# A change to a kernel

A Trainium2 kernel in raw Bass. Each change is traced through the code before it is run; then its result is given, and at the end why.

## The inputs

From the reference program:

~~~python
kernel_name = 'mk_seq_preln_d1_jaxref_r8_8492e7'
~~~

The reference program's inputs, by name, type and shape:

~~~text
L0_attn_x: float32 [2, 1024, 128]
L0_attn_h_filter: float32 [4, 128]
L0_attn_g_filter: float32 [4, 128]
L0_attn_h_synth: float32 [4, 128]
L0_attn_g_synth: float32 [4, 128]
L0_attn_norm_gamma: float32 [128]
L0_attn_norm_beta: float32 [128]
L0_ffn_gate_w: float32 [16, 128]
L0_ffn_up_w: float32 [16, 512, 128]
L0_ffn_up_b: float32 [16, 512]
L0_ffn_gw: float32 [16, 512, 128]
L0_ffn_gb: float32 [16, 512]
L0_ffn_down_w: float32 [16, 128, 512]
L0_ffn_down_b: float32 [16, 128]
L0_ffn_sh_gate_w: float32 [256, 128]
L0_ffn_sh_up_w: float32 [256, 128]
L0_ffn_sh_down_w: float32 [128, 256]
~~~

## The kernel

This version passes the check below. Parts that the changes do not touch are left out, as marked.

~~~python
from contextlib import ExitStack
import concourse.bass as bass
from concourse import mybir
ALU = mybir.AluOpType
ACT = mybir.ActivationFunctionType
AX = mybir.AxisListType
F32 = mybir.dt.float32
F16 = mybir.dt.float16
BF16 = mybir.dt.bfloat16
I32 = mybir.dt.int32
U32 = mybir.dt.uint32
U16 = mybir.dt.uint16
P = 128
LN_EPS = 1e-5
ATTN_EPS = 1e-6
HEAD = 8
def wavelet_attention_moe(nc, x, packed, weights, shared, down_b, out):
    NB, SEQ, C = x.shape
    TOK = NB * SEQ
    E, _, KINDS, FT, _ = weights.shape
    SHT = shared.shape[1] // KINDS
    CAP = -(-TOK * 2 // E)
    BLK = TOK // 256
    BPB = BLK // NB
    NT = TOK // P
    N1, N2 = SEQ // 2, SEQ // 4
    ROW = C + E
    GBUF = 6
    CH = CAP // P
    BITS = 30
    LOW = 14
    HI = 16
    h_rows = nc.dram_tensor("h_rows", [TOK, ROW], F32)
    ctx = ExitStack()
    with ctx:
        ctx.enter_context(nc.allow_low_precision(reason="exact integers"))
        def sb(name, shape, dt=F32):
            return ctx.enter_context(nc.sbuf_tensor(name, shape, dt))
        def sem(name):
            return ctx.enter_context(nc.semaphore(name))
        bank = [ctx.enter_context(nc.psum_tensor(f"bank{i}", [P, 512], F32)) for i in range(8)]
        ident = sb("ident", [P, P])
        same8 = sb("same8", [P, P])
        same8_bf = sb("same8_bf", [P, P], BF16)
        earlier = sb("earlier", [P, P], BF16)
# ... lines 46 to 49 left out
        consts = sb("consts", [P, packed.shape[1]])
        taps = consts[:, 0:16]
        gate_wT = consts[:, 16:32]
        biasT = consts[:, 32:160].rearrange("p (k j e) -> p k j e", k=2, j=FT)
        gamma_bc = consts[:, 160:160 + C]
        beta_bc = consts[:, 160 + C:160 + 2 * C]
        kvz = sb("kvz", [P, NB, C + C // HEAD])
        rden = sb("rden", [P, NB, N2 // P, C // HEAD])
        attn_tok = sb("attn_tok", [P, NB, N2 // P, C])
        comb = sb("comb", [P, 2, 3])
        diag = sb("diag", [P, 14, P])
        sh_wT = sb("sh_wT", [P, 6, P])
        x_tok = sb("x_tok", [P, NT, C])
        x1 = sb("x1", [P, NT, C])
        hrow = sb("hrow", [P, NT, ROW])
        hT = sb("hT", [P, NT, P])
        wT = sb("wT", [P, E, KINDS, FT, P])
        area = sb("area", [P, 2048 + 4 * 514 + 2 * 516 + 2 * 514 * 2 + 4 * 258])
        at = [0]
        def carve(n, base=None):
            if base is not None:
                at[0] = base
            a = area[:, at[0]:at[0] + n]
            at[0] += n
            return a
# ... lines 75 to 82 left out
        one_lo = carve(2048).bitcast(F16).rearrange("p (n b e) -> p n b e", b=HI, e=8)
        sel = carve(5 * 256).rearrange("p (k n) -> p k n", k=5)
        key = carve(3 * 128).bitcast(U16).rearrange("p (k n) -> p k n", k=3)
        bits = carve(512).bitcast(I32).rearrange("p (k n) -> p k n", k=2)
# ... lines 87 to 102 left out
        SGB = 1024 // CAP
        sgate_e = sgate[:, :, :].rearrange("p t n -> p (t n)").rearrange("p (s n) -> p s n", n=CAP)
        UP_BANKS = [bank[i] for i in (0, 1, 2, 6, 7)]
        def up_bank(q):
            return UP_BANKS[q % len(UP_BANKS)]
# ... lines 108 to 110 left out
        rstd = sb("rstd", [P, NT])
# ... lines 112 to 131 left out
        s_rstd = sem("s_rstd")
        s_const = sem("s_const")
        s_shift = sem("s_shift")
        s_pad = sem("s_pad")
        s_xnv = sem("s_xnv")
# ... lines 137 to 142 left out
        s_kT = sem("s_kT")
        s_attn = sem("s_attn")
        s_attnT = sem("s_attnT")
        s_apv = sem("s_apv")
        s_apa = sem("s_apa")
        s_up2h = sem("s_up2h")
        s_up2 = sem("s_up2")
        s_r1v = sem("s_r1v")
        s_r1a = sem("s_r1a")
        s_stats = sem("s_stats")
        s_aff = sem("s_aff")
        s_x1b = sem("s_x1b")
        s_hnv = sem("s_hnv")
        s_hna = sem("s_hna")
        s_xnT = sem("s_xnT")
        s_xp = sem("s_xp")
        s_l1 = sem("s_l1")
        s_l2 = sem("s_l2")
        s_exp = sem("s_exp")
        s_q = sem("s_q")
        s_qvT = sem("s_qvT")
        s_kv = sem("s_kv")
        s_kvm = sem("s_kvm")
        s_nd = sem("s_nd")
        s_up1 = sem("s_up1")
        s_t = sem("s_t")
        s_hTp = sem("s_hTp")
        s_hT = sem("s_hT")
        s_logit = sem("s_logit")
        s_score = sem("s_score")
        s_scT = sem("s_scT")
        s_hrow = sem("s_hrow")
# ... lines 175 to 211 left out
        PHASE = ((1, 0), (0, 1), (1, 1), (0, 2))
        TAPS = (((0, 0), (1, 1), (2, 2)), ((3, 1), (4, 2)))
        def tap_sum(f, k):
            return (taps[:, 8 + 4 * f:9 + 4 * f], comb[:, f, 2:3], taps[:, 11 + 4 * f:12 + 4 * f],
                    comb[:, f, 0:1], comb[:, f, 1:2])[k]
        NORMS = [("x", 0), ("x", 1), ("t", 0), ("t", 1), ("x1", 0), ("t", 2), ("x1", 1), ("t", 3), ("x1", 2), ("x1", 3)]
        def norm_no(kind, g):
            return NORMS.index((kind, g)) + 1
        def norm_tiles_of(n):
            kind, g = NORMS[n - 1]
            return tiles(g) if kind == "x" else group(g)
        LAST = NT // 4 - 1
        def group(g):
            return slice(4 * g, 4 * g + 4)
        def psum_t(i):
            return bank[i // 4][:, (i % 4) * P:(i % 4 + 1) * P]
        def tiles(b):
            return slice(b * NT // NB, (b + 1) * NT // NB)
        ROUNDS = [b for b in range(BITS - LOW - 2, -1, -2)] + [b for b in range(LOW - 2, -1, -2)]
        PERIOD = 5
        block = ctx.enter_context(nc.Block())
        @block.sync
        def _(sp):
            def load_x(b):
                sp.dma_start(x_tok[:, tiles(b), :].rearrange("p (k r) c -> p k (r c)", r=2),
                             x_v[:, b * BPB:(b + 1) * BPB, :]).then_inc(s_x[b], 16)
            load_x(0)
            sp.dma_start(consts[:, :], packed).then_inc(s_const, 16)
            load_x(1)
            sp.dma_start(sh_wT[:, :, :], shared).then_inc(s_shw, 16)
            for e in range(E):
                sp.dma_start(wT[:, e, :, :, :], weights[e]).then_inc(s_wT[e], 16)
            for b in range(NB):
                sp.wait_ge(s_hna, 2 * (b + 1))
                if b == NB - 1:
                    sp.wait_ge(s_hnv, 1)
                sp.wait_ge(s_hrow, 1)
                sp.dma_start(h_v[:, b * BPB:(b + 1) * BPB, :],
                             hrow[:, tiles(b), :].rearrange("p (k r) c -> p k (r c)", r=2)).then_inc(s_hstore, 16)
            sp.dma_start(down_b_bc[:, :, :].rearrange("p e c -> p (e c)"),
                         down_b.rearrange("e c -> (e c)").partition_broadcast(P)).then_inc(s_db_in, 16)
            for n in range(NT // 4):
                sp.wait_ge(s_base, n + 1)
                sp.dma_start(out_v[:, 2 * n:2 * n + 2, :],
                             x1[:, 4 * n:4 * n + 4, :].rearrange("p (k r) c -> p k (r c)", r=2)).then_inc(s_store, 16)
            sp.wait_ge(s_hstore, 16 * NB)
            sp.wait_ge(s_store, 16 * (NT // 4))
            sp.wait_ge(s_scat, 16 * CH * E)
        @block.gpsimd
        def _(pool):
            step = [0]
            def link(ins):
                step[0] += 1
                ins.then_inc(s_pool, 1)
                pool.wait_ge(s_pool, step[0])
            link(pool.memset(ident[:, :], 0.0))
            pool.affine_select(out=ident[:, :], in_=ident[:, :], compare_op=ALU.not_equal, fill=1.0, base=0,
                               pattern=[[-1, P]], channel_multiplier=1).then_inc(s_ident, 1)
            pool.memset(half_pow[:, :], -0.5)
# ... lines 271 to 289 left out
            link(pool.affine_select(out=sel_lo[:, :], in_=sel_lo[:, :], compare_op=ALU.is_ge, fill=0.0, base=7,
                                    pattern=[[-1, P]], channel_multiplier=8))
            pool.iota(token_no[:, :], pattern=[[1, 2], [256, BLK], [0, E]], base=0, channel_multiplier=2,
                      allow_small_or_imprecise_dtypes=True).then_inc(s_masks, 1)
            def norm_scale(n):
                w = norm_tiles_of(n)
                pool.wait_ge(s_stats, n)
                pool.tensor_tensor(rstd[:, w], var_eps[:, w], half_pow[:, w], ALU.pow).then_inc(s_rstd, 1)
            norm_scale(1)
            norm_scale(2)
            pool.wait_ge(s_const, 16)
            pool.wait_ge(s_xp, 4)
            acc, part = h1p[:, 1, 1:N1 + 1], sgate[:, 0, :]
            for k, (r, o) in enumerate(PHASE):
                dst = part if k else acc
                link(pool.tensor_tensor(dst, xp[:, r, 1, o:o + N1], taps[:, 4 + k:5 + k].to_broadcast([P, N1]), ALU.mult))
                if k:
                    ins = pool.tensor_tensor(acc, acc, part, ALU.add)
                    if k < 3:
                        link(ins)
            ins.then_inc(s_h1p, 1)
            pool.wait_ge(s_xnv, NB)
            pool.wait_ge(s_xna, NB)
            pool.tensor_tensor(x_tok[:, :, :], x_tok[:, :, :],
                               beta_bc.unsqueeze(1).to_broadcast([P, NT, C]), ALU.add).then_inc(s_xb, 1)
            for n in range(3, len(NORMS) + 1):
                norm_scale(n)
            def shared_add(n):
                pool.wait_ge(s_shdn, n + 1)
                x1_n = x1[:, group(n), :].rearrange("p i c -> p (i c)")
                pool.tensor_tensor(x1_n, sh_down[:, :], x1_n, ALU.add).then_inc(s_base, 1)
            pool.wait_ge(s_hna, LAST + 1)
            pool.wait_ge(s_hnv, 1)
            for n in range(LAST + 1):
                for t in range(SHT):
                    pool.wait_ge(s_shsil, SHT * n + t + 1)
                    pool.wait_ge(s_shupe, SHT * n + t + 1)
                    if n >= 2:
                        pool.wait_ge(s_shout, n - 1)
                    pool.tensor_tensor(sh_hid[:, n % 2, t, :], sh_up[:, t, :], sgate[:, t, :], ALU.mult).then_inc(s_shhid, 1)
                if n:
                    shared_add(n - 1)
            def gather(e):
                g, k = divmod(e, 8)
                if e % 8 == 0:
                    pool.wait_ge(s_rows, g + 1)
                if e >= GBUF:
                    pool.wait_ge(s_eo, CH * (e - GBUF + 1))
                for c in range(CH):
                    pool.indirect_dma_start(out=gath[:, e % GBUF, c, :], out_offset=None, in_=h_rows[:, :],
                                            in_offset=bass.IndirectOffsetOnAxis(ap=rows[:, g, c, k:k + 1], axis=0),
                                            ).then_inc(s_gath[e % GBUF], 16)
            def scatter(e):
                g, k = divmod(e, 8)
                if e == 0:
                    pool.wait_ge(s_store, 16 * (NT // 4))
                else:
                    pool.wait_ge(s_scat, 16 * CH * e)
                for c in range(CH):
                    pool.wait_ge(s_eo, CH * e + c + 1)
                    pool.indirect_dma_start(out=out_rows, in_=eo[:, e % 2, c, :], in_offset=None,
                                            out_offset=bass.IndirectOffsetOnAxis(ap=rows[:, g, c, k:k + 1], axis=0),
                                            compute_op=ALU.add).then_inc(s_scat, 16)
            pool.wait_ge(s_hstore, 16 * NB)
            for e in range(GBUF - 1):
                gather(e)
                if e == 3:
                    shared_add(LAST)
            for e in range(E):
                if e + GBUF - 1 < E:
                    gather(e + GBUF - 1)
                scatter(e)
        def weigh(act, e):
            act.wait_ge(s_eb, e + 1)
            for c in range(CH):
                act.activation(eo[:, e % 2, c, :], eo[:, e % 2, c, :], ACT.Copy,
                               scale=gath[:, e % GBUF, c, C + e:C + e + 1]).then_inc(s_eo, 1)
        @block.scalar
        def _(act):
            def diagonals(first, scales):
                for k, scale in enumerate(scales):
                    last = act.activation(diag[:, first + k, :], ident[:, :], ACT.Copy, scale=scale)
                last.then_inc(s_diag, 1)
            def norm_tiles(those, dst, src):
                for i in those:
                    last = act.activation(dst(i), src(i), ACT.Identity, bias=shift[:, i:i + 1],
                                          scale=rstd[:, i:i + 1])
                return last
            def norm_x(b):
                act.wait_ge(s_shift, b + 1)
                norm_tiles(range(8 * b + 1, 8 * b + 8, 2), lambda i: xn_tok[:, i, :],
                           lambda i: x_tok[:, i, :]).then_inc(s_xna, 1)
            def keep_xp(b, r):
                act.wait_ge(s_xnT, 2 * b + r + 1)
                act.copy(xp[:, r, b, 1:N1 + 1], bank[2 * b + r][:, :]).then_inc(s_xp, 1)
            act.wait_ge(s_ident, 1)
            act.wait_ge(s_const, 16)
            diagonals(0, [taps[:, 4 + k:5 + k] for k in range(4)])
            norm_x(0)
            act.wait_ge(s_pad, 1)
            keep_xp(0, 0)
            keep_xp(0, 1)
            norm_x(1)
            keep_xp(1, 0)
            keep_xp(1, 1)
            act.wait_ge(s_comb, 1)
            diagonals(9, [tap_sum(1, k) for k in range(5)])
            diagonals(4, [tap_sum(0, k) for k in range(5)])
            act.wait_ge(s_h1, 1)
            act.copy(h1p[:, 0, 1:N1 + 1], bank[4][:, :]).then_inc(s_h1a, 1)
            act.wait_ge(s_l2, 1)
            act.activation(expf[:, :], l2f[:, :], ACT.Exp).then_inc(s_exp, 1)
            act.wait_ge(s_qvT, 1)
            act.copy(vT[:, :], bank[6][:, :]).then_inc(s_vT, 1)
            act.wait_ge(s_qvT, 2)
            act.copy(kT[:, :], bank[7][:, :]).then_inc(s_kT, 1)
            act.wait_ge(s_attnT, 2)
            act.copy(ap_[:, 1, 1:N2 + 1], bank[7][:, 0:N2]).then_inc(s_apa, 1)
            for b in range(NB):
                act.wait_ge(s_up2, b + 1)
                act.copy(r1p[:, b, 2:N1 + 2:2], bank[5 + b][:, 0:N2]).then_inc(s_r1a, 1)
            def normalise_sum(g):
                act.wait_ge(s_shift, norm_no("t", g))
                norm_tiles(range(4 * g, 4 * g + 4), lambda i: x1[:, i, :], psum_t).then_inc(s_aff, 1)
            def features(g):
                act.wait_ge(s_shift, norm_no("x1", g))
                norm_tiles(range(4 * g, 4 * g + (2 if g == LAST else 4)), lambda i: hrow[:, i, 0:C],
                           lambda i: x1[:, i, :]).then_inc(s_hna, 1)
            def keep_hT(g):
                act.wait_ge(s_hTp, g + 1)
                act.copy(hT[:, group(g), :].rearrange("p i t -> p (i t)"), bank[6 + g % 2][:, :]).then_inc(s_hT, 1)
            normalise_sum(0)
            normalise_sum(1)
            for g in range(LAST + 1):
                if g + 2 <= LAST:
                    normalise_sum(g + 2)
                features(g)
                if g:
                    keep_hT(g - 1)
            keep_hT(LAST)
            act.wait_ge(s_logit, 1)
            act.activation(sel[:, 0, :], bank[4][:, 0:256], ACT.Sigmoid).then_inc(s_score, 1)
            act.wait_ge(s_score, 1)
            act.copy(hrow[:, :, C:ROW].rearrange("p (k r) e -> p k r e", r=2),
                     sel[:, 0, :].rearrange("p (r e k) -> p k r e", r=2, e=E)).then_inc(s_hrow, 1)
            def keep_down(n):
                act.wait_ge(s_shout, n + 1)
                if n:
                    act.wait_ge(s_base, n)
                act.copy(sh_down[:, :], bank[4][:, :]).then_inc(s_shdn, 1)
            for n in range(LAST + 1):
                for t in range(SHT):
                    if n:
                        act.wait_ge(s_shhid, SHT * (n - 1) + t + 1)
                    act.wait_ge(s_shg, SHT * n + t + 1)
                    act.activation(sgate[:, t, :], bank[t][:, :], ACT.Silu).then_inc(s_shsil, 1)
                    act.wait_ge(s_shu, SHT * n + t + 1)
                    act.copy(sh_up[:, t, :], bank[2 + t][:, :]).then_inc(s_shupe, 1)
                if n:
                    keep_down(n - 1)
            keep_down(LAST)
            for q in range(E * FT):
                e, j = divmod(q, FT)
                act.wait_ge(s_gu, q + 1)
                if q >= SGB:
# ... lines 455 to 461 left out
        def _(dve):
            step = [0]
            def link(ins):
                step[0] += 1
                ins.then_inc(s_dve, 1)
                dve.wait_ge(s_dve, step[0])
            def row_stats(n, src):
                w = norm_tiles_of(n)
                for i in range(w.start, w.stop):
                    last = dve.bn_stats(stats[:, i, :], src(i))
                link(last)
                for i in range(w.start, w.stop):
                    last = dve.bn_aggr(mean_var[:, i, :], stats[:, i, :])
                link(last)
                dve.tensor_scalar(var_eps[:, w], mean_var[:, w, 1], LN_EPS, None, ALU.add).then_inc(s_stats, 1)
            def norm_shift(n):
                w = norm_tiles_of(n)
                dve.wait_ge(s_rstd, n)
                dve.scalar_tensor_tensor(shift[:, w], mean_var[:, w, 0], -1.0, rstd[:, w], ALU.mult, ALU.mult).then_inc(s_shift, 1)
            def norm_tiles(those, dst, src):
                for i in those:
                    last = dve.tensor_scalar(dst(i), src(i), rstd[:, i:i + 1], shift[:, i:i + 1], ALU.mult, ALU.add)
                return last
            dve.wait_ge(s_ident, 1)
            dve.tensor_reduce(pick[:, :], ident[:, :].rearrange("p (a e) -> p e a", e=8), AX.X, ALU.add)
            tok = lambda i: x_tok[:, i, :]
            dve.wait_ge(s_x[0], 16)
            row_stats(1, tok)
            dve.wait_ge(s_const, 16)
            syn = taps[:, 8:16].rearrange("p (f k) -> p f k", f=2)
            dve.tensor_tensor(comb[:, :, 0:1], syn[:, :, 0:1], syn[:, :, 1:2], ALU.add)
            dve.tensor_tensor(comb[:, :, 1:2], syn[:, :, 2:3], syn[:, :, 3:4], ALU.add)
            dve.tensor_tensor(comb[:, :, 2:3], syn[:, :, 1:2], syn[:, :, 2:3], ALU.add).then_inc(s_comb, 1)
            dve.wait_ge(s_x[1], 16)
            row_stats(2, tok)
            for b in range(NB):
                norm_shift(b + 1)
                dve.wait_ge(s_shift, b + 1)
                norm_tiles(range(8 * b, 8 * b + 8, 2), lambda i: xn_tok[:, i, :], tok).then_inc(s_xnv, 1)
            for b in range(NB):
                dve.wait_ge(s_xp, 2 * b + 2)
                dst = l1p[:, b, 1:N1 + 1]
                for k, (r, o) in enumerate(PHASE):
                    src = xp[:, r, b, o:o + N1]
                    if k == 0:
                        ins = dve.tensor_scalar(dst, src, taps[:, 0:1], None, ALU.mult)
                    else:
                        ins = dve.scalar_tensor_tensor(dst, src, taps[:, k:k + 1], dst, ALU.mult, ALU.add)
                    if k < 3:
                        link(ins)
                ins.then_inc(s_l1, 1)
            dve.wait_ge(s_l1, NB)
            def level2(dst, t0):
                link(dve.tensor_scalar(dst, l1p[:, :, 0:N1:2], taps[:, t0:t0 + 1], None, ALU.mult))
                for k in range(1, 4):
                    ins = dve.scalar_tensor_tensor(dst, l1p[:, :, k:k + N1:2], taps[:, t0 + k:t0 + k + 1], dst,
                                                   ALU.mult, ALU.add)
                    if k < 3:
                        link(ins)
                return ins
# ... lines 522 to 533 left out
            dve.tensor_tensor(kvz[:, :, 0:C], bank[6][:, 0:256].rearrange("p (b n) -> p b n", b=NB),
                              same8[:, :].unsqueeze(1).to_broadcast([P, NB, P]), ALU.mult).then_inc(s_kvm, 1)
            dve.wait_ge(s_nd, 1)
            nd = [bank[6 + b][:, 0:2 * (C + 16)].rearrange("p (t c) -> p t c", t=2) for b in range(NB)]
# ... lines 538 to 540 left out
            for b in range(NB):
                dve.tensor_tensor(attn_tok[:, b, :, :].rearrange("p t (h d) -> p t h d", d=HEAD),
                                  nd[b][:, :, 0:C].rearrange("p t (h d) -> p t h d", d=HEAD),
                                  rden[:, b, :, :].unsqueeze(3).to_broadcast([P, N2 // P, C // HEAD, HEAD]),
                                  ALU.mult).then_inc(s_attn, 1)
            dve.wait_ge(s_attnT, 1)
            dve.tensor_copy(ap_[:, 0, 1:N2 + 1], bank[6][:, 0:N2]).then_inc(s_apv, 1)
            dve.wait_ge(s_up2h, 1)
            for b in range(NB):
                dve.wait_ge((s_apv, s_apa)[b], 1)
                dst = r1p[:, b, 1:N1 + 1:2]
                for k, o in TAPS[0]:
                    ins = dve.scalar_tensor_tensor(dst, ap_[:, b, o:o + N2], tap_sum(0, k),
                                                   dst if k else bank[4][:, b * N2:(b + 1) * N2], ALU.mult, ALU.add)
                    if k < 2:
                        link(ins)
                ins.then_inc(s_r1v, 1)
            def x1_t(i):
                return x1[:, i, :]
            def stats_of_sum(g):
                dve.wait_ge(s_up1, g + 1)
                row_stats(norm_no("t", g), psum_t)
            def block_out(g):
                dve.wait_ge(s_aff, g + 1)
                link(dve.tensor_tensor(x1[:, group(g), :], x1[:, group(g), :],
                                       gamma_bc.unsqueeze(1).to_broadcast([P, 4, C]), ALU.mult))
                if g == 0:
                    dve.wait_ge(s_xb, 1)
                dve.tensor_tensor(x1[:, group(g), :], x1[:, group(g), :], x_tok[:, group(g), :], ALU.add).then_inc(s_x1b, 1)
            def stats_of_x1(g):
                dve.wait_ge(s_x1b, g + 1)
                row_stats(norm_no("x1", g), x1_t)
            stats_of_sum(0)
            norm_shift(norm_no("t", 0))
            for g in range(LAST + 1):
                if g < LAST:
                    stats_of_sum(g + 1)
                block_out(g)
                if g:
                    norm_shift(norm_no("x1", g - 1))
                if g < LAST:
                    norm_shift(norm_no("t", g + 1))
                stats_of_x1(g)
            norm_shift(norm_no("x1", LAST))
            dve.wait_ge(s_shift, len(NORMS))
            norm_tiles(range(4 * LAST + 2, 4 * LAST + 4), lambda i: hrow[:, i, 0:C], x1_t).then_inc(s_hnv, 1)
            dve.wait_ge(s_scT, 1)
            link(dve.tensor_copy(score2[:, :].rearrange("p (t r) -> p r t", r=2),
                                 bank[5][:, 0:256].rearrange("p (r t) -> p r t", r=2)))
            high, low1, both = (key[:, k, :] for k in range(3))
            link(dve.tensor_scalar(bits[:, 0, :], score2[:, :].bitcast(I32), LOW, None, ALU.arith_shift_right))
            dve.tensor_copy(high, bits[:, 0, :])
            thr, reached, cand, base, ktab = (search[:, a:b] for a, b in ((0, 1), (1, 2), (2, 5), (5, 8), (8, 11)))
            dve.memset(thr, 0.0)
            for k in range(3):
                dve.memset(cand[:, k:k + 1], float((k + 1) << ROUNDS[0]))
                last = dve.memset(ktab[:, k:k + 1], float(k + 1))
            link(last)
            keys = high
            for r, bit in enumerate(ROUNDS):
# ... lines 601 to 604 left out
                if r == 0:
                    link(dve.tensor_scalar(bits[:, 1, :], score2[:, :].bitcast(I32), (1 << LOW) - 1, None, ALU.bitwise_and))
                    dve.tensor_scalar(low1, bits[:, 1, :], 1.0, None, ALU.add)
                if bit:
                    dve.wait_ge(s_dve, step[0])
                    link(dve.scalar_tensor_tensor(base, ktab, float(1 << (bit - 2)), thr.to_broadcast([P, 3]), ALU.mult, ALU.add))
                dve.wait_ge(s_tot, r + 1)
                link(dve.tensor_scalar(search[:, 11:14], bank[5][:, 509:512], float(CAP), 0.0, ALU.is_ge, ALU.add,
                                       accum_out=reached))
                if bit:
                    link(dve.scalar_tensor_tensor(cand, reached.to_broadcast([P, 3]), float(1 << bit), base, ALU.mult, ALU.add))
                ins = dve.scalar_tensor_tensor(thr, reached, float(1 << bit), thr, ALU.mult, ALU.add)
                step[0] += 1
                ins.then_inc(s_dve, 1)
# ... lines 619 to 632 left out
            dve.tensor_scalar(eq, both, thr, 0.0, ALU.is_equal, ALU.add,
                              accum_out=cnt[:, 2:3]).then_inc(s_cnt, 1)
            dve.wait_ge(s_cnt, len(ROUNDS) + 1)
            dve.tensor_tensor_scan(scan_gt, gt, gt, 0.0, ALU.add, ALU.max)
            link(dve.tensor_tensor_scan(scan_eq, eq, eq, 0.0, ALU.add, ALU.max))
            dve.wait_ge(s_tot, len(ROUNDS) + 1)
            dve.scalar_tensor_tensor(slot_gt, scan_gt, bank[5][:, 510:511], gt, ALU.add, ALU.mult)
            dve.scalar_tensor_tensor(slot_eq, scan_eq, bank[5][:, 511:512], eq, ALU.add, ALU.mult).then_inc(s_pos, 1)
            dve.wait_ge(s_posT, 1)
            link(dve.tensor_scalar(slot_i[:, 0, :].rearrange("p (r k e) -> p r k e", r=2, k=BLK),
# ... lines 643 to 647 left out
            def one_hot(dst, k, g):
                part = slot_h[:, k, :].rearrange("p (n e) -> p n e", e=8)[:, g::2, :]
                for a in range(HI):
                    last = dve.tensor_scalar(dst[:, g::2, a, :], part, float(a), None, ALU.is_equal)
                return last
            def times_token(g):
                lo = one_lo[:, g::2, :, :]
                tok_g = token_no[:, :].rearrange("p (n e) -> p n e", e=8)[:, g::2, :]
                return dve.tensor_tensor(lo, lo, tok_g.unsqueeze(2).to_broadcast([P, NT, HI, 8]), ALU.mult)
            def own_expert(g):
                dve.wait_ge(s_tab, g + 1)
                link(dve.tensor_tensor(ext[:, 0:P].rearrange("p (b e) -> p b e", e=8),
                                       bank[6 + g][:, 0:P].rearrange("p (b e) -> p b e", e=8),
                                       pick[:, :].unsqueeze(1).to_broadcast([P, HI, 8]), ALU.mult))
                dve.tensor_reduce(itab[:, g * HI:(g + 1) * HI], ext[:, 0:P].rearrange("p (b e) -> p b e", e=8), AX.X,
                                  ALU.add).then_inc(s_itab, 1)
            def keep_table(g):
                dve.wait_ge(s_itT, g + 1)
                dve.tensor_copy(itabT[:, g * P:(g + 1) * P], bank[5][0:HI, 0:P]).then_inc(s_itTe, 1)
            def slot_rows(g):
                dve.wait_ge(s_spread, g + 1)
                link(dve.tensor_tensor(ext[:, P:2 * P].rearrange("p (g e a) -> p g e a", g=CH, e=8),
                                       bank[5][:, P:2 * P].rearrange("p (g a e) -> p g e a", g=CH, e=8),
                                       pick[:, :].unsqueeze(1).unsqueeze(1).to_broadcast([P, CH, 8, 8]), ALU.mult))
                dve.tensor_reduce(rows[:, g, :, :].rearrange("p c e -> p (c e)"),
                                  ext[:, P:2 * P].rearrange("p (m a) -> p m a", a=8), AX.X, ALU.add).then_inc(s_rows, 1)
# ... lines 674 to 685 left out
            def keep_x(e):
                dve.wait_ge(s_xsT, e + 1)
                if e >= 2:
                    dve.wait_ge(s_gu, FT * (e - 1))
                dve.tensor_copy(xselT[:, e % 2, :], bank[5][:, 0:CAP]).then_inc(s_xs, 1)
            def add_bias(e):
                dve.wait_ge(s_dn, e + 1)
                if e >= 2:
                    dve.wait_ge(s_scat, 16 * CH * (e - 1))
                dve.tensor_tensor(eo[:, e % 2, :, :], bank[3 + e % 2][:, 0:CAP].rearrange("p (c d) -> p c d", c=CH),
                                  down_b_bc[:, e, :].unsqueeze(1).to_broadcast([P, CH, C]), ALU.add).then_inc(s_eb, 1)
            dve.wait_ge(s_db_in, 16)
            keep_x(0)
            for q in range(E * FT):
                e, j = divmod(q, FT)
                dve.wait_ge(s_sil, q + 1)
                if e >= 2:
                    dve.wait_ge(s_dn, e - 1)
                dve.scalar_tensor_tensor(hidden[:, e % 2, j, :], up_bank(q)[:, 0:CAP], biasT[:, 0, j, e:e + 1],
                                         sgate_e[:, q % SGB, :], ALU.add, ALU.mult).then_inc(s_hid, 1)
                if j == 1 and e > 0:
                    add_bias(e - 1)
                if j == 2 and e + 1 < E:
                    keep_x(e + 1)
            add_bias(E - 1)
        @block.tensor
        def _(pe):
            pe.wait_ge(s_ident, 1)
            def stay_warm(n, spare):
                for _ in range(n):
                    pe.matmul(spare[:, 0:P], ident[:, :], ident[:, :], start=True, stop=True)
            stay_warm(18, bank[7])
            for b in range(NB):
                for r in range(2):
                    pe.wait_ge((s_xnv, s_xna)[r], b + 1)
                    for k in range(BPB):
                        last = pe.transpose(bank[2 * b + r][:, k * P:(k + 1) * P], xn_tok[:, 2 * (b * BPB + k) + r, :],
                                            ident[:, :])
                    last.then_inc(s_xnT, 1)
            pe.wait_ge(s_diag, 1)
            pe.wait_ge(s_xp, 2)
            for k, (r, o) in enumerate(PHASE):
                last = pe.matmul(bank[4][:, :], diag[:, k, :], xp[:, r, 0, o:o + N1], start=(k == 0), stop=(k == 3))
            last.then_inc(s_h1, 1)
            def place(n, t):
                blk, par = divmod(4 * n + t, 2)
                return blk // BPB, par, (blk % BPB) * P, bank[n][:, t * P:(t + 1) * P]
            def add_xn(n):
                pe.wait_ge(s_xp, 2 * (n // 2) + 2)
                for t in range(4):
                    b, par, m0, dst = place(n, t)
                    pe.matmul(dst, xp[:, par, b, m0 + 1:m0 + 1 + P], ident[:, :], start=(t == 0), stop=False,
                              skip_group_check=True)
            def synth(n, those, band, d0):
                for t in those:
                    b, par, m0, dst = place(n, t)
                    for k, o in TAPS[par]:
                        last = pe.matmul(dst, band[:, b, m0 + o:m0 + o + P], diag[:, d0 + k, :], start=False,
                                         stop=(d0 == 4 and o == 2), skip_group_check=True)
                return last
            def synth2_high(n, those=range(4)):
                if n // 2 == 0:
                    pe.wait_ge(s_h1a, 1)
                else:
                    pe.wait_ge(s_h1p, 1)
                pe.wait_ge(s_diag, 2)
                synth(n, those, h1p, 9)
            def synth2_low(n):
                pe.wait_ge(s_diag, 3)
                pe.wait_ge(s_r1v, n // 2 + 1)
                pe.wait_ge(s_r1a, n // 2 + 1)
                synth(n, range(4), r1p, 4).then_inc(s_up1, 1)
# ... lines 758 to 790 left out
            for b in range(NB):
                pe.wait_ge(s_attn, b + 1)
                for t in range(2):
                    last = pe.transpose(bank[6 + b][:, t * P:(t + 1) * P], attn_tok[:, b, t, :], ident[:, :])
                last.then_inc(s_attnT, 1)
            def synth1_odd(b, band, d0):
                for k, o in TAPS[1]:
                    last = pe.matmul(bank[5 + b][:, 0:N2], diag[:, d0 + k, :], band[:, b, o:o + N2],
                                     start=(d0 == 9 and k == 3), stop=(d0 == 4 and o == 2), skip_group_check=True)
                return last
            synth1_odd(0, h2p, 9)
            pe.wait_ge(s_diag, 3)
            pe.wait_ge(s_apv, 1)
            synth1_odd(0, ap_, 4).then_inc(s_up2, 1)
            synth1_odd(1, h2p, 9)
            synth2_low(0)
            pe.wait_ge(s_apa, 1)
            synth1_odd(1, ap_, 4).then_inc(s_up2, 1)
            synth2_high(1, (2, 3))
            synth2_low(1)
            for n in (2, 3):
                synth2_high(n)
                synth2_low(n)
            def features_T(n):
                pe.wait_ge(s_hna, n + 1)
                if n == LAST:
                    pe.wait_ge(s_hnv, 1)
                if n >= 2:
                    pe.wait_ge(s_hT, n - 1)
                for t in range(4):
                    last = pe.transpose(bank[6 + n % 2][:, t * P:(t + 1) * P], hrow[:, 4 * n + t, 0:C], ident[:, :])
                last.then_inc(s_hTp, 1)
            def router(n):
                pe.wait_ge(s_hT, n + 1)
                for i in range(4 * n, 4 * n + 4):
                    blk, par = divmod(i, 2)
                    o = par * P + blk
                    last = pe.matmul(bank[4][:, o:par * P + P:BLK], hT[:, i, :], gate_wT, start=True, stop=True)
                return last
            WARM_T = (8, 8, 2, 4)
            WARM_1 = 2
            WARM_I, WARM_E, WARM_S, WARM_L, WARM_C = 0, 0, 3, 3, 3
            for g in range(LAST + 1):
                pe.wait_ge(s_x1b, g + 1)
                stay_warm(WARM_T[g], bank[5])
                features_T(g)
                if g:
                    router(g - 1)
            last = router(LAST)
            last.then_inc(s_logit, 1)
            stay_warm(WARM_L, bank[6])
            pe.wait_ge(s_score, 1)
            for r in range(2):
                last = pe.transpose(bank[5][:, r * P:(r + 1) * P], sel[:, 0, r * P:(r + 1) * P], ident[:, :])
            last.then_inc(s_scT, 1)
            pe.wait_ge(s_masks, 1)
            def count(n):
                pe.wait_ge(s_cnt, n)
                pe.matmul(bank[5][:, 509:512], same8_bf[:, :], cnt[:, 0:3], start=True, stop=True).then_inc(s_tot, 1)
            def shared_up(n, t, kind):
                if n:
                    pe.wait_ge((s_shsil, s_shupe)[kind], SHT * (n - 1) + t + 1)
                rhs = hT[:, 4 * n:4 * n + 4, :].rearrange("p i t -> p (i t)")
                pe.matmul(bank[2 * kind + t][:, :], sh_wT[:, 2 * kind + t, :], rhs, start=True,
                          stop=True).then_inc((s_shg, s_shu)[kind], 1)
            def shared_down(n, t):
                pe.wait_ge(s_shhid, SHT * (n + 1))
                if n:
                    pe.wait_ge(s_shdn, n)
                for k in range(SHT):
                    last = pe.matmul(bank[4][:, t * P:(t + 1) * P], sh_hid[:, n % 2, k, t * P:(t + 1) * P], sh_wT[:, 4 + k, :],
                                     start=(k == 0), stop=(k == SHT - 1))
                if t == 3:
                    last.then_inc(s_shout, 1)
            stay_warm(WARM_C, bank[6])
            pe.wait_ge(s_shw, 16)
            pe.wait_ge(s_scT, 1)
            for r in range(len(ROUNDS)):
                count(r + 1)
                n, part = divmod(r, PERIOD)
                if n < LAST and part < 4:
                    shared_up(n, part // 2, part % 2)
                    if n:
                        shared_down(n - 1, part)
                else:
                    stay_warm(WARM_S, bank[6])
            pe.wait_ge(s_cnt, len(ROUNDS) + 1)
            pe.matmul(bank[5][:, 510:511], earlier[:, :], cnt[:, 1:2], start=True, stop=True)
            pe.matmul(bank[5][:, 511:512], same8_bf[:, :], cnt[:, 1:2], start=True, stop=False)
            pe.matmul(bank[5][:, 511:512], earlier[:, :], cnt[:, 2:3], start=False, stop=True).then_inc(s_tot, 1)
            pe.wait_ge(s_pos, 1)
            for r in range(2):
                pe.matmul(bank[5][:, r * P:(r + 1) * P], score2[:, r:256:2], ident[:, :], start=True, stop=False)
                last = pe.matmul(bank[5][:, r * P:(r + 1) * P], sel[:, 4, r:256:2], ident[:, :], start=False, stop=True)
            last.then_inc(s_posT, 1)
            for t in range(4):
                shared_down(LAST - 1, t)
                shared_up(LAST, t // 2, t % 2)
            stay_warm(WARM_I, bank[6])
            def table(g):
                pe.wait_ge(s_hot, g + 1)
                for i in range(NT):
                    n = 2 * i + g
                    last = pe.matmul(bank[6 + g][:, 0:P], one_hi[:, n, :, :].rearrange("p a e -> p (a e)"),
                                     one_lo[:, n, :, :].rearrange("p b e -> p (b e)"), start=(i == 0), stop=(i == NT - 1))
                last.then_inc(s_tab, 1)
            def turn_table(g):
                pe.wait_ge(s_itab, g + 1)
                pe.transpose(bank[5][0:HI, 0:P], itab[:, g * HI:(g + 1) * HI], ident[:, :]).then_inc(s_itT, 1)
            def spread(g):
                pe.wait_ge(s_itTe, g + 1)
                pe.matmul(bank[5][:, P:2 * P], sel_lo[:, :], itabT[:, g * P:(g + 1) * P], start=True,
                          stop=True).then_inc(s_spread, 1)
            table(0)
            turn_table(0)
            spread(0)
            table(1)
            pe.wait_ge(s_shupe, SHT * (LAST + 1))
            stay_warm(WARM_1, bank[3])
            pe.wait_ge(s_rows, 1)
            turn_table(1)
            spread(1)
            def turn_x(e):
                pe.wait_ge(s_gath[e % GBUF], 16 * CH * (e // GBUF + 1))
                if e == 0:
                    pe.wait_ge(s_rows, 2)
                else:
                    pe.wait_ge(s_xs, e)
                for c in range(CH):
                    last = pe.transpose(bank[5][:, c * P:(c + 1) * P], gath[:, e % GBUF, c, 0:C], ident[:, :])
                last.then_inc(s_xsT, 1)
            LAG = 3
# ... lines 923 to 939 left out
            for q in range(E * FT):
# ... lines 941 to 944 left out
                if q >= len(UP_BANKS):
                    pe.wait_ge(s_hid, q - len(UP_BANKS) + 1)
                pe.matmul(up_bank(q)[:, 0:CAP], wT[:, e, 0, j, :], xselT[:, e % 2, :], start=True, stop=True)
                pe.matmul(up_bank(q)[:, CAP:2 * CAP], wT[:, e, 1, j, :], xselT[:, e % 2, :], start=True,
                          stop=True).then_inc(s_gu, 1)
                if q >= LAG:
                    down(q - LAG)
# ... lines 952 to 955 left out
_OUTS = [((2, 1024, 128), 'float32')]
def _laid_out(inputs):
# ... lines 958 to 961 left out
    E, F, D = ffn("up_w").shape
# ... lines 963 to 975 left out
def kernel(**inputs):
# ... lines 977 to 982 left out
    for name, a in _laid_out(inputs).items():
        arrays[f"in_{name}_dram"] = a
        args.append(nc.dram_tensor(f"in_{name}_dram", a.shape, _mybir.dt.from_np(a.dtype), kind="ExternalInput").ap())
    for i, (shape, dtype) in enumerate(_OUTS):
        dt = _mybir.dt.from_np(_np.dtype(dtype))
        args.append(nc.dram_tensor(f"out_{i}_dram", shape, dt, kind="ExternalOutput").ap())
# ... lines 989 to 992 left out
~~~

## The check

Each version is built for the chip and then run in the instruction-level simulator with its race detector on. The run must end, and the outputs must be finite and agree with the reference within bounds. A version can fail by a data race, a semaphore race, a deadlock, NaN or inf, wrong values, a read of memory that it has not written, or a refusal by the build. The simulator fills memory that was never written with NaN and refuses most reads of bytes that still belong to an earlier tile.

## Change 1, to the kernel above

~~~diff
--- before.py
+++ after.py
@@ -59,6 +59,10 @@
         comb = sb("comb", [P, 2, 3])
         diag = sb("diag", [P, 14, P])
         sh_wT = sb("sh_wT", [P, 6, P])
+        centre = sb("centre", [P, P])
+        gate_cT = sb("gate_cT", [P, E])
+        x1T = sb("x1T", [P, 2, 512])
+        logits = sb("logits", [P, 256])
         x_tok = sb("x_tok", [P, NT, C])
         x1 = sb("x1", [P, NT, C])
         hrow = sb("hrow", [P, NT, ROW])
@@ -152,7 +156,12 @@
         s_stats = sem("s_stats")
         s_aff = sem("s_aff")
         s_x1b = sem("s_x1b")
-        s_hnv = sem("s_hnv")
+        s_centre = sem("s_centre")
+        s_gcp = sem("s_gcp")
+        s_gc = sem("s_gc")
+        s_x1Tp = sem("s_x1Tp")
+        s_x1T = sem("s_x1T")
+        s_scaled = sem("s_scaled")
         s_hna = sem("s_hna")
         s_xnT = sem("s_xnT")
         s_xp = sem("s_xp")
@@ -243,8 +252,6 @@
                 sp.dma_start(wT[:, e, :, :, :], weights[e]).then_inc(s_wT[e], 16)
             for b in range(NB):
                 sp.wait_ge(s_hna, 2 * (b + 1))
-                if b == NB - 1:
-                    sp.wait_ge(s_hnv, 1)
                 sp.wait_ge(s_hrow, 1)
                 sp.dma_start(h_v[:, b * BPB:(b + 1) * BPB, :],
                              hrow[:, tiles(b), :].rearrange("p (k r) c -> p k (r c)", r=2)).then_inc(s_hstore, 16)
@@ -318,8 +325,6 @@
                 pool.wait_ge(s_shdn, n + 1)
                 x1_n = x1[:, group(n), :].rearrange("p i c -> p (i c)")
                 pool.tensor_tensor(x1_n, sh_down[:, :], x1_n, ALU.add).then_inc(s_base, 1)
-            pool.wait_ge(s_hna, LAST + 1)
-            pool.wait_ge(s_hnv, 1)
             for n in range(LAST + 1):
                 for t in range(SHT):
                     pool.wait_ge(s_shsil, SHT * n + t + 1)
@@ -385,6 +390,8 @@
             act.wait_ge(s_ident, 1)
             act.wait_ge(s_const, 16)
             diagonals(0, [taps[:, 4 + k:5 + k] for k in range(4)])
+            act.wait_ge(s_gcp, 1)
+            act.copy(gate_cT[:, :], bank[6][:, 0:E]).then_inc(s_gc, 1)
             norm_x(0)
             act.wait_ge(s_pad, 1)
             keep_xp(0, 0)
@@ -413,22 +420,29 @@
                 norm_tiles(range(4 * g, 4 * g + 4), lambda i: x1[:, i, :], psum_t).then_inc(s_aff, 1)
             def features(g):
                 act.wait_ge(s_shift, norm_no("x1", g))
-                norm_tiles(range(4 * g, 4 * g + (2 if g == LAST else 4)), lambda i: hrow[:, i, 0:C],
+                norm_tiles(range(4 * g, 4 * g + 4), lambda i: hrow[:, i, 0:C],
                            lambda i: x1[:, i, :]).then_inc(s_hna, 1)
+            def keep_x1T(g):
+                act.wait_ge(s_x1Tp, g + 1)
+                act.copy(x1T[:, g % 2, :], bank[6 + g % 2][:, :]).then_inc(s_x1T, 1)
             def keep_hT(g):
                 act.wait_ge(s_hTp, g + 1)
                 act.copy(hT[:, group(g), :].rearrange("p i t -> p (i t)"), bank[6 + g % 2][:, :]).then_inc(s_hT, 1)
             normalise_sum(0)
             normalise_sum(1)
-            for g in range(LAST + 1):
-                if g + 2 <= LAST:
-                    normalise_sum(g + 2)
-                features(g)
-                if g:
-                    keep_hT(g - 1)
-            keep_hT(LAST)
-            act.wait_ge(s_logit, 1)
-            act.activation(sel[:, 0, :], bank[4][:, 0:256], ACT.Sigmoid).then_inc(s_score, 1)
+            keep_x1T(0)
+            normalise_sum(2)
+            features(0)
+            keep_x1T(1)
+            normalise_sum(3)
+            features(1)
+            keep_x1T(2)
+            keep_x1T(3)
+            act.wait_ge(s_scaled, 1)
+            act.activation(sel[:, 0, :], logits[:, :], ACT.Sigmoid).then_inc(s_score, 1)
+            features(2)
+            keep_hT(0)
+            features(3)
             act.wait_ge(s_score, 1)
             act.copy(hrow[:, :, C:ROW].rearrange("p (k r) e -> p k r e", r=2),
                      sel[:, 0, :].rearrange("p (r e k) -> p k r e", r=2, e=E)).then_inc(s_hrow, 1)
@@ -438,6 +452,8 @@
                     act.wait_ge(s_base, n)
                 act.copy(sh_down[:, :], bank[4][:, :]).then_inc(s_shdn, 1)
             for n in range(LAST + 1):
+                if n:
+                    keep_hT(n)
                 for t in range(SHT):
                     if n:
                         act.wait_ge(s_shhid, SHT * (n - 1) + t + 1)
@@ -484,6 +500,7 @@
                 return last
             dve.wait_ge(s_ident, 1)
             dve.tensor_reduce(pick[:, :], ident[:, :].rearrange("p (a e) -> p e a", e=8), AX.X, ALU.add)
+            dve.tensor_scalar(centre[:, :], ident[:, :], -1.0 / C, None, ALU.add).then_inc(s_centre, 1)
             tok = lambda i: x_tok[:, i, :]
             dve.wait_ge(s_x[0], 16)
             row_stats(1, tok)
@@ -582,8 +599,11 @@
                     norm_shift(norm_no("t", g + 1))
                 stats_of_x1(g)
             norm_shift(norm_no("x1", LAST))
-            dve.wait_ge(s_shift, len(NORMS))
-            norm_tiles(range(4 * LAST + 2, 4 * LAST + 4), lambda i: hrow[:, i, 0:C], x1_t).then_inc(s_hnv, 1)
+            dve.wait_ge(s_logit, 1)
+            dve.tensor_tensor(logits[:, :].rearrange("p (r e k) -> p r e k", r=2, e=E),
+                              bank[4][:, 0:256].rearrange("p (r e k) -> p r e k", r=2, e=E),
+                              rstd[:, :].rearrange("p (k r) -> p r k", r=2).unsqueeze(2).to_broadcast([P, 2, E, BLK]),
+                              ALU.mult).then_inc(s_scaled, 1)
             dve.wait_ge(s_scT, 1)
             link(dve.tensor_copy(score2[:, :].rearrange("p (t r) -> p r t", r=2),
                                  bank[5][:, 0:256].rearrange("p (r t) -> p r t", r=2)))
@@ -715,6 +735,9 @@
                 for _ in range(n):
                     pe.matmul(spare[:, 0:P], ident[:, :], ident[:, :], start=True, stop=True)
             stay_warm(18, bank[7])
+            pe.wait_ge(s_centre, 1)
+            pe.wait_ge(s_const, 16)
+            pe.matmul(bank[6][:, 0:E], centre[:, :], gate_wT, start=True, stop=True).then_inc(s_gcp, 1)
             for b in range(NB):
                 for r in range(2):
                     pe.wait_ge((s_xnv, s_xna)[r], b + 1)
@@ -813,32 +836,41 @@
                 synth2_low(n)
             def features_T(n):
                 pe.wait_ge(s_hna, n + 1)
-                if n == LAST:
-                    pe.wait_ge(s_hnv, 1)
+                if n == 0:
+                    pe.wait_ge(s_x1T, LAST + 1)
                 if n >= 2:
                     pe.wait_ge(s_hT, n - 1)
                 for t in range(4):
                     last = pe.transpose(bank[6 + n % 2][:, t * P:(t + 1) * P], hrow[:, 4 * n + t, 0:C], ident[:, :])
                 last.then_inc(s_hTp, 1)
+            def turn_x1(n):
+                pe.wait_ge(s_x1b, n + 1)
+                if n >= 2:
+                    pe.wait_ge(s_x1T, n - 1)
+                for t in range(4):
+                    last = pe.transpose(bank[6 + n % 2][:, t * P:(t + 1) * P], x1[:, 4 * n + t, :], ident[:, :])
+                last.then_inc(s_x1Tp, 1)
             def router(n):
-                pe.wait_ge(s_hT, n + 1)
-                for i in range(4 * n, 4 * n + 4):
-                    blk, par = divmod(i, 2)
+                pe.wait_ge(s_x1T, n + 1)
+                for t in range(4):
+                    blk, par = divmod(4 * n + t, 2)
                     o = par * P + blk
-                    last = pe.matmul(bank[4][:, o:par * P + P:BLK], hT[:, i, :], gate_wT, start=True, stop=True)
+                    last = pe.matmul(bank[4][:, o:par * P + P:BLK], x1T[:, n % 2, t * P:(t + 1) * P], gate_cT[:, :],
+                                     start=True, stop=True)
                 return last
             WARM_T = (8, 8, 2, 4)
             WARM_1 = 2
             WARM_I, WARM_E, WARM_S, WARM_L, WARM_C = 0, 0, 3, 3, 3
+            pe.wait_ge(s_gc, 1)
             for g in range(LAST + 1):
-                pe.wait_ge(s_x1b, g + 1)
                 stay_warm(WARM_T[g], bank[5])
-                features_T(g)
+                turn_x1(g)
                 if g:
                     router(g - 1)
             last = router(LAST)
             last.then_inc(s_logit, 1)
-            stay_warm(WARM_L, bank[6])
+            features_T(0)
+            stay_warm(WARM_L, bank[7])
             pe.wait_ge(s_score, 1)
             for r in range(2):
                 last = pe.transpose(bank[5][:, r * P:(r + 1) * P], sel[:, 0, r * P:(r + 1) * P], ident[:, :])
@@ -850,6 +882,7 @@
             def shared_up(n, t, kind):
                 if n:
                     pe.wait_ge((s_shsil, s_shupe)[kind], SHT * (n - 1) + t + 1)
+                pe.wait_ge(s_hT, n + 1)
                 rhs = hT[:, 4 * n:4 * n + 4, :].rearrange("p i t -> p (i t)")
                 pe.matmul(bank[2 * kind + t][:, :], sh_wT[:, 2 * kind + t, :], rhs, start=True,
                           stop=True).then_inc((s_shg, s_shu)[kind], 1)
@@ -862,7 +895,7 @@
                                      start=(k == 0), stop=(k == SHT - 1))
                 if t == 3:
                     last.then_inc(s_shout, 1)
-            stay_warm(WARM_C, bank[6])
+            features_T(1)
             pe.wait_ge(s_shw, 16)
             pe.wait_ge(s_scT, 1)
             for r in range(len(ROUNDS)):
@@ -872,8 +905,8 @@
                     shared_up(n, part // 2, part % 2)
                     if n:
                         shared_down(n - 1, part)
-                else:
-                    stay_warm(WARM_S, bank[6])
+                elif n < LAST - 1:
+                    features_T(n + 2)
             pe.wait_ge(s_cnt, len(ROUNDS) + 1)
             pe.matmul(bank[5][:, 510:511], earlier[:, :], cnt[:, 1:2], start=True, stop=True)
             pe.matmul(bank[5][:, 511:512], same8_bf[:, :], cnt[:, 1:2], start=True, stop=False)
~~~

### Trace

**Step 1. The diff in order.**
- New SBUF: `centre` [P,P], `gate_cT` [P,E], `x1T` [P,2,512], `logits` [P,256].
- `s_hnv` goes. `s_centre`, `s_gcp`, `s_gc`, `s_x1Tp`, `s_x1T`, `s_scaled` come.
- sync: the `s_hnv` wait before the last `h_v` store goes.
- gpsimd: waits on `s_hna` and `s_hnv` before the shared loop go.
- scalar: copies bank 6 to `gate_cT`. `features` covers 4 tiles for every g. `keep_x1T` is new. Sigmoid reads `logits`. `features(2)`, `features(3)` and `keep_hT` come later.
- vector: writes `centre`. `logits` = bank 4 times `rstd`. The two LAST tiles of `hrow` are no longer written there.
- tensor: gate matmul into bank 6, `turn_x1` into banks 6/7, router from `x1T`. `features_T` moves to after the router and into the rounds. `shared_up` waits `s_hT`. Some warm matmuls go or move to bank 7.

**Step 2. Start-up.** Does the gate product stall anything? Vector writes `centre` after `s_ident`. PE waits `s_centre` and `s_const`, writes `bank[6][:, 0:E]` and increments `s_gcp`. ACT waits that, copies and increments `s_gc`. Vector needs nothing from either, so there is no cycle. The next bank 6 use on PE comes after the transposes that wait `s_xna`. ACT increments `s_xna` after the bank 6 copy in its FIFO, so the read is over. Operands: `centre` [128,128] and `gate_wT` [128,16], both fp32 in SBUF, output in PSUM. Legal.

**Step 3. Algebra.** Is the router result the same? `centre` is I - 1/128, symmetric, so `gate_cT` is the gate with its column means removed. Then x1·gate_c = (x1 - mean)·gate. `features` applies only `rstd` and `shift` = -mean·rstd, without gamma, so hT·gate equals that times `rstd`. Only fp32 rounding differs.

**Step 4. Layout of `logits`.** BLK = 2048/256 = 8, E = 16. Tile i = 2·blk+par goes to columns par·128+blk, step 8, 16 of them. Tile 5 (blk 2, par 1): 130, 138, ..., 250. The view `(r e k)` puts e·8+blk inside r. `rstd` as `(k r) -> p r k` gives index 2k+r, which is tile i. `unsqueeze(2)` broadcasts over e. Three free dims each and one PSUM input are legal.

Is `rstd` final by then? `norm_shift(norm_no("x1", LAST))` waits `s_rstd` 10, the last norm. For each group the x1 norm is later than the x and t norms, so all 16 columns hold x1 values.

**Step 5. ACT, DVE and PE cycle through the groups.** ACT: sum0, sum1, x1T0, sum2, feat0, x1T1, sum3, feat1, x1T2, x1T3.
- x1T0 needs `s_x1Tp` 1, hence `s_x1b` 1, hence `s_aff` 1: met.
- sum2 needs `s_shift` 6, from DVE trip g=1 after `s_aff` 2: met. feat0 needs 5.
- x1T1 needs `s_x1b` 2. sum3 needs `s_shift` 8, from trip g=2 after `s_aff` 3. feat1 needs 7.
- x1T2 needs `s_x1b` 3. x1T3 needs `s_x1b` 4, after `s_aff` 4.

PE reaches `turn_x1` after `synth2_low(3)`, whose `s_r1a` increments lie earlier in ACT. `turn_x1(2)` wants `s_x1T` 1 and `turn_x1(3)` wants 2. No cycle.

**Step 6. Reuse of `x1T`.** Can `keep_x1T(2)` overwrite slot 0 under `router(0)`? PE order is turn0, turn1, router0, turn2, router1, turn3, router2, router3. ACT waits `s_x1Tp` 3, set by turn2. The Trainium skill's TensorE page has matmuls start and complete in program order, so router0 is finished. `keep_x1T(3)` likewise follows router1.

**Step 7. Banks 6 and 7.** `turn_x1(0)` into bank 6: its old readers were the `ap_` copy (`s_apv` waited) and the r1 copy (`s_r1a` 2 waited in `synth2_low(2)`). Bank 7: `s_apa` waited. `features_T(0)` waits `s_x1T` 4, so both banks are evacuated. The warm matmuls on bank 7 follow `router(LAST)`, which also waited 4. `features_T(1)` writes bank 7 with no reader pending. `features_T(2)` waits `s_hT` 1 and `features_T(3)` waits `s_hT` 2. The warm matmuls into bank 6 inside the rounds are gone, so they cannot destroy transposes. Before `table(0)` and `table(1)`, `shared_up(LAST, ...)` waited `s_hT` 4. Settled.

**Step 8. Banks 4 and 5.** DVE now reads bank 4. The next PE write there is `shared_down`, after PE's `s_score` 1, which follows `s_scaled` 1 through ACT. Bank 5's warm matmuls and score transposes share PE.

**Step 9. Rounds.** ROUNDS has 8 + 7 = 15 entries. r=0..3: `shared_up(0)` waits `s_hT` 1. ACT's `keep_hT(0)` stands after `features(2)` and needs `s_hTp` 1, given before PE's `s_score` wait. r=4: `features_T(2)` needs `s_hna` 3. r=5: `shared_up(1,0,0)` needs `s_hT` 2. ACT's `keep_hT(1)` follows its n=0 evacuations, fed by r=0..3, and needs `s_hTp` 2, given by `features_T(1)` before the rounds. r=9: `features_T(3)` needs `s_hna` 4. r=10 needs `s_hT` 3, after ACT's `keep_down(0)` with `s_shout` 1 from r=8. r=14: n=2 does nothing. After the rounds, `shared_down(2,0)` needs `s_shhid` 6 and `s_shdn` 2, and `shared_up(3,...)` needs `s_hT` 4. ACT reaches `keep_hT(3)` after `keep_down(1)`, needing `s_shout` 2 (r=13) and `s_base` 1. All arrive.

**Step 10. Pool's removed waits.** Does `shared_add` write `x1` under late readers? `shared_add(0)` follows `s_shdn` 1, then `s_shout` 1, from PE after it waited `s_hna` 1 and its own `turn_x1(0)`. For n=1, `features_T(1)` waited `s_hna` 2. For n=2 and 3, `s_shout` 3 and 4 follow `features_T(3)` with `s_hna` 4. Every group has a semaphore chain.

**Step 11. `hrow` and store.** `features(3)` now writes tiles 12..15, so `s_hna` 4 covers what `s_hnv` did. ACT's expert-column copy waits `s_score`, and sync waits `s_hrow`. `features_T` reads only `0:C`.

**Step 12. `sel` and late features.** `sel` lies in `area`, over earlier data. The sigmoid still follows `s_logit`, through `s_scaled`, so PE's synthesis reads are done. `features(2)` and `features(3)` now overlap DVE's writes of `score2`, `key` and `bits`. Printed `rstd`, `x1` and `hrow` are separate buffers; the declaration of `shift` is left out and stays unjudged.

**Step 13. Space.** Growth is 512 + 64 + 4096 + 1024 = 5696 bytes per partition. `sgate`, `stats` and others are declared in left-out lines, so no total can be formed.

**Step 14. Weighing.** No printed line yields a race, cycle or wrong index. The riskiest new access is the `x1T` slot reuse, closed by `act.wait_ge(s_x1Tp, g + 1)` with PE's in-order completion. Left over are a selection flip from changed rounding, unseen space, and an unseen alias. The forecast is that the version passes.

Verdict before the run: it passes the check (chance of passing: 84 in 100).

### Result

The version passed the check. It also gave the right result on a Trainium2 chip.

## Why change 1 passed

A near version failed with a data race:

~~~text
PsumBankConflict: PSUM bank conflict (core 0): DVE READ(bank4) and the earlier PE WRITE(bank4) both use PSUM bank 4, partitions 0-31, and nothing orders them: the earlier instruction is PE instruction #227 and engine DVE is only synchronized with PE instructions through #220.
Prior Instruction I-1979 :  PE Matmult out=[dt.float32@bank4_set:[[512, 128], [1, 128]]] in=[dt.float32@ident_set:[[128, 128], [1, 128]], dt.float32@ident_set:[[128, 128], [1, 128]]] start_tensor_calc=True stop_tensor_calc=True tile_size=(128, 128) tile_position=(0, 0) 
[cut]
~~~

From that version to this one:

~~~diff
--- before.py
+++ after.py
@@ -871,5 +871,5 @@
             last.then_inc(s_logit, 1)
             features_T(0)
-            stay_warm(WARM_L, bank[4])
+            stay_warm(WARM_L, bank[7])
             pe.wait_ge(s_score, 1)
             for r in range(2):
~~~

The easiest place to break was PSUM bank 4. DVE now reads the router result straight from it (`bank[4][:, 0:256]` in the `logits` product), after `dve.wait_ge(s_logit, 1)`. PE raises `s_logit` on the last router matmul and carries on: `features_T(0)`, then `stay_warm(WARM_L, bank[7])`, before `pe.wait_ge(s_score, 1)`. None of that waits for DVE. It is safe because those instructions write banks 6 and 7. The next printed PE write to bank 4, in `shared_down`, comes after `s_score`, which ACT raises only after waiting `s_scaled` from the DVE read.

The near version sent the three warm matmuls to `bank[4]`. Its message names DVE READ(bank4) against the PE WRITE(bank4), PE #227, with DVE synchronized only through #220. Four transposes and three warm matmuls after #220 make #227, so #220 is likely the last router matmul and #227 the third warm one; its `ident` operands fit.

The rule stands in the message and on the Trainium skill's PSUM page: two engines may not use one bank and quadrant at once, whatever the columns. PE's program order gives DVE nothing for the matmuls that PE issues after the one that raises `s_logit`.

The trace in hindsight. Steps 7 and 8 decided it: bank 7 for the warm matmuls, and the next bank 4 write after `s_score`, which follows `s_scaled`. Step 2 has a false reason, "Vector needs nothing from either": DVE later waits `s_xp`, raised by ACT after its `s_gcp` wait, and `s_logit`, raised by PE after `s_gc`. No cycle arises because DVE raises `s_centre` before those waits. The recounts hold: 15 rounds, columns 130 to 250, 5696 bytes. Step 2's next bank 6 use and step 12's view of `area` and `shift` rest partly on left-out lines. The pass settles the open doubts about space, an alias and a selection flip for the inputs tested.

To carry over. When a change lets another engine read a PSUM bank directly, list every matmul, filler included, that PE issues between raising the ready semaphore and its first wait that follows that read, and check that none writes that bank.
